# A change to a kernel

A Trainium2 kernel in raw Bass. Each change is traced through the code before it is run; then its result is given, and at the end why.

## The inputs

From the reference program:

~~~python
kernel_name = 'mk_gnn_resnorm_d4_gnn_r32_4a254e'
~~~

The reference program's inputs, by name, type and shape:

~~~text
x: float32 [3125, 64]
src: int32 [103125]
dst: int32 [103125]
edge_type_16: int32 [103125]
edge_weight: float32 [103125]
L0_gnn_weight: float32 [16, 64, 64]
L1_gnn_W: float32 [64, 128]
L1_gnn_b: float32 [64]
L3_gnn_fc_w: float32 [64, 384]
L3_gnn_bias: float32 [64]
L3_gnn_prelu_a: float32 []
~~~

## The kernel

This version passes the check below. Parts that the changes do not touch are left out, as marked.

~~~python
import concourse.bass as bass
import concourse.mybir as mybir
from contextlib import ExitStack
F32 = mybir.dt.float32
BF16 = mybir.dt.bfloat16
I32 = mybir.dt.int32
ALU = mybir.AluOpType
ACT = mybir.ActivationFunctionType
AX = mybir.AxisListType
P = 128
N = 3125
E = 103125
F = 64
RELS = 16
EPS = 1e-5
CH = -(-N // P)
LAST = N - (CH - 1) * P
TILES = -(-E // P)
TG = -(-TILES // P)
TP = TG * P
FULL_G = E // (P * P)
REST_T = (E - FULL_G * P * P) // P
REST_E = E - (FULL_G * P + REST_T) * P
WIN = 10
WC = WIN * CH
WS = WC + 2
TPW = 4
STEPS = CH
WPS = -(-CH * P // (STEPS * WIN))
WINS = STEPS * WPS
BLK = WPS * WIN
TPC = 35
GG = 7
XT = 8
XC = 16
RC = 3 * P
SLOTS = 4
SLOT = [j % 3 for j in range(WPS - 1)] + [3]
AFTER = [[] for _ in range(2)] + [list(range(TPC * j // (WPS - 2), TPC * (j + 1) // (WPS - 2))) for j in range(WPS - 2)]
DB = WPS - 2
assert TPC % GG == 0 and WPS % 3 == 1 and WINS + STEPS <= RC and TILES + XC + TPC < TP
YB = 4
GB = 3
GROUPS = -(-STEPS // GB)
GN = GB * BLK
LASTB = STEPS - (GROUPS - 1) * GB
COLS = STEPS * BLK
CG = 5
CI = CH // CG
SL = CI * BLK
D1 = F + 1
def build(nc, x_in, src_in, dst_in, type_in, weight_in, rel_w, l1_w, l1_b, fc_w, fc_b, prelu_a, out):
    with ExitStack() as ctx:
        def sb(name, shape, dt=F32):
            return ctx.enter_context(nc.sbuf_tensor(name, shape, dt))
        def sem(name):
            return ctx.enter_context(nc.semaphore(name))
        class Arena:
            def __init__(self, name, size):
                self.size, self.at = size, 0
                self.tensor = sb(name, [P, size // 4])
            def restart(self):
                self.at = 0
            def take(self, shape, dt=F32):
                count = 1
                for n in shape[1:]:
                    count *= n
                words = -(-count * (2 if dt == BF16 else 4) // 4)
                a = self.tensor[0:shape[0], self.at // 4:self.at // 4 + words]
                self.at += 4 * words
                assert self.at <= self.size, (self.at, self.size)
                a = a if dt == F32 else a.bitcast(dt)
                if len(shape) == 3:
                    a = a.rearrange("p (a b) -> p a b", b=shape[2])
                if len(shape) == 4:
                    a = a.rearrange("p (a b c) -> p a b c", b=shape[2], c=shape[3])
                if len(shape) == 5:
                    a = a.rearrange("p (a b c d) -> p a b c d", b=shape[2], c=shape[3], d=shape[4])
                return a
        prep = Arena("prep_then_blocks_then_ring", 2 * CG * GB * SL * 4 + P * 4)
        loop = Arena("loop_then_dense", 9 * CH * F * 4 + CH * 2 * F * 4 + 2 * 512 * 4)
        y_dram = nc.dram_tensor("rel_rows", (CH * P * RELS, F), F32, kind="Internal").ap()
        def matrix(name):
            return (nc.dram_tensor(name, (GROUPS - 1, CG, P, GB * SL), F32, kind="Internal").ap(),
                    nc.dram_tensor(name + "_last", (CG, P, LASTB * SL), F32, kind="Internal").ap())
        weights_t, counts_t = matrix("weights_t"), matrix("counts_t")
        range_dram = nc.dram_tensor("ranges", (6, P), F32, kind="Internal").ap()
        ident = sb("ident", [P, P])
        ident2 = sb("ident2", [P, F])
        iota_b = sb("iota_b", [P, 256], BF16)
        iota_f = sb("iota_f", [P, P])
        win_base = sb("win_base", [P, WINS])
        chunk_base = sb("chunk_base", [P, STEPS])
        tile_no = sb("tile_no", [P, TG])
        tile_left = sb("tile_left", [P, TG])
        wa2_t = sb("wa2_t", [P, F])
        wb_t = sb("wb_t", [F, F])
        fc_t = sb("fc_t", [P, 3, F])
        ones_row = sb("ones_row", [1, P])
        small = sb("small", [P, 2 * F + 1])
# ... lines 101 to 112 left out
        t_min = sb("t_min", [P, TG])
        t_max = sb("t_max", [P, TG])
# ... lines 115 to 118 left out
        first_dst = sb("first_dst", [P, RC])
        last_dst = sb("last_dst", [P, RC])
        range_red = sb("range_red", [P, 2, 3])
        range_t = sb("range_t", [6, P])
# ... lines 123 to 128 left out
        tab_lo = sb("tab_lo", [1, RC], I32)
        tab_ex = sb("tab_ex", [1, RC], I32)
        tab_cum = sb("tab_cum", [1, RC], I32)
        tab_any = sb("tab_any", [1, STEPS], I32)
        e_stage = sb("e_stage", [P, WPS, TPW * 3])
# ... lines 134 to 139 left out
        slots_end, loop.at = loop.at, 5 * TP * 4
# ... lines 141 to 146 left out
        loop.at = max(loop.at, slots_end)
# ... lines 148 to 154 left out
        gathered = sb("gathered", [P, TPC, D1])
        gid_stage = sb("gid_stage", [P, TPC], I32)
        x_gathered = sb("x_gathered", [P, XC, D1])
        x_gid_stage = sb("x_gid_stage", [P, XC], I32)
        accs = Arena("sums_then_product", max((2 * STEPS + 1) * D1, COLS) * 4)
        acc = accs.take([P, 1 + STEPS, D1])
        acc2 = accs.take([P, STEPS, D1])
        x0 = sb("x0", [P, CH, F])
        prep.restart()
        ring = prep.take([P, 2 * CG, GB * SL])
        y_t = accs.tensor[:, 0:COLS]
        loop.restart()
        ln_h, ln_c, ln_q, x1, x2, x3, u1, u2, u3 = [loop.take([P, CH, F]) for _ in range(9)]
        feats = loop.take([P, CH, 2, F])
        feats_t = loop.take([P, 2, 512])
        x1t = feats[0:F, :, :, :].rearrange("p c i f -> p (c i f)")
        ln_m = sb("ln_m", [P, 4, CH])
        ln_s = sb("ln_s", [P, 4, CH])
# ... lines 173 to 177 left out
        ps = ctx.enter_context(nc.psum_tensor("ps", [P, 8, 512], F32))
# ... lines 179 to 225 left out
        x_ids_staged = sem("x_ids_staged")
# ... lines 227 to 230 left out
        landed = [sem(f"slice_landed_{s}") for s in range(2 * CG)]
        slice_used = sem("slice_used")
        x_ready = sem("x_ready")
        sum_copied = sem("sum_copied")
        node_put = sem("node_put")
        node_free = sem("node_free")
        x1t_put = sem("x1t_put")
        x1t_copied = sem("x1t_copied")
        sq_in = sem("sq_in")
        sq_out = sem("sq_out")
# ... lines 241 to 243 left out
        ft_put = sem("ft_put")
        ft_copied = sem("ft_copied")
        fc_put = sem("fc_put")
        out_ready = sem("out_ready")
        out_stored = sem("out_stored")
        sp_passed = sem("sp_passed")
        pe_passed = sem("pe_passed")
        pool_passed = sem("pool_passed")
        dve_passed = sem("dve_passed")
        EDGE_ARRAYS = [(gid_f, e_gid), (lo_f, e_all[:, :, 0]), (key_f, e_all[:, :, 1]), (w_f, e_all[:, :, 2]), (dst_f, e_dst)]
        FLAT = "p a b -> p (a b)"
        def edges_view(dram):
            a = FULL_G * P * P
            b = a + REST_T * P
            return (dram[0:a].rearrange("(h p e) -> p h e", p=P, e=P),
                    dram[a:b].rearrange("(p e) -> p e", e=P),
                    dram[b:E].rearrange("(p e) -> p e", p=1))
        PRODUCTS = [(counts_t, x1), (weights_t, x2), (weights_t, x3), (weights_t, u1), (weights_t, u2), (weights_t, u3)]
        def general_tile(eng, lo, done, trip, size, width):
            return nc.s_assert_within(eng.snap(lo + done + trip * size), 0, TP - width, skip_runtime_bounds_check_because=
                                      "the trips end within one trip of the last real tile, which leaves room up to TP")
        def range_of(eng, table, n, most):
            return eng.value_load(table[0:1, bass.ds(n, 1)], min_val=0, max_val=most)
        block = ctx.enter_context(nc.Block())
        @block.sync
        def _(sp):
            sp.dma_start(x0[:, 0:CH - 1, :], x_in[0:(CH - 1) * P, :].rearrange("(c p) f -> p c f", p=P)).then_inc(x_loaded, 16)
            sp.wait_ge(x_tail_zero, 1)
            sp.dma_start(x0[0:LAST, CH - 1, :], x_in[(CH - 1) * P:N, :]).then_inc(x_loaded, 16)
            sp.dma_start(rel_sb[:, :, :], rel_w.rearrange("r i o -> i r o")).then_inc(rel_loaded, 16)
            for n, (dram, tile) in enumerate([(src_in, src_i), (dst_in, dst_i), (type_in, typ_i), (weight_in, w_f)]):
                whole, tiles, rest = edges_view(dram)
                sp.dma_start(tile[:, 0:FULL_G, :], whole).then_inc(main_loaded[n], 16)
                if n == 0:
                    sp.wait_ge(pads_set, 4)
                sp.dma_start(tile[0:REST_T, FULL_G, :], tiles).then_inc(main_loaded[n], 16)
                sp.dma_start(tile[REST_T:REST_T + 1, FULL_G, 0:REST_E], rest).then_inc(main_loaded[n], 16)
            sp.dma_start(l1_rows[:, 0, :], l1_w[:, 0:F]).then_inc(w_loaded, 16)
            sp.dma_start(l1_rows[:, 1, :], l1_w[:, 0:F]).then_inc(w_loaded, 16)
            sp.dma_start(l1_rows[:, 2, :], l1_w[:, F:2 * F]).then_inc(w_loaded, 16)
            sp.dma_start(fc_rows[:, :], fc_w).then_inc(w_loaded, 16)
            sp.dma_start(small_row[0:1, 0:F], l1_b.rearrange("(a n) -> a n", a=1)).then_inc(w_loaded, 16)
            sp.dma_start(small_row[0:1, F:2 * F], fc_b.rearrange("(a n) -> a n", a=1)).then_inc(w_loaded, 16)
            sp.dma_start(small_row[0:1, 2 * F:2 * F + 1], prelu_a.rearrange("(a n) -> a n", a=1)).then_inc(w_loaded, 16)
            sp.wait_ge(range_turned, 1)
            sp.dma_start(range_dram, range_t[:, :]).then_inc(range_stored, 16)
            sp.wait_ge(range_stored, 16)
            sp.dma_start(r_red[:, :, :], range_dram.rearrange("(o m b) p -> o m (b p)", o=1, m=2)).then_inc(range_back, 16)
            sp.sem_inc(blk_free, 2)
            views = [m[0].rearrange("g a p (b s) -> g b p a s", b=GB) for m in (weights_t, counts_t)]
            last_views = [m[1].rearrange("a p (b s) -> b p a s", b=LASTB) for m in (weights_t, counts_t)]
            def store(step, to):
                sp.wait_ge(win_out, WPS * step + WPS + 3)
                sp.sem_inc(sp_passed, 1)
                sp.wait_ge(step_done, step + 1)
                sp.sem_inc(sp_passed, 1)
                for m in range(2):
                    sp.dma_start(to[m], stage[:, bass.ds(step % 2, 1), m, :, :].rearrange("p o (a c) d -> p (o a) (c d)", a=CG)).then_inc(blk_stored, 16)
                sp.wait_ge(blk_stored, 32 * step + 32)
                sp.sem_inc(blk_free, 1)
            with sp.Fori(0, GROUPS - 1) as g:
                for b in range(GB):
                    store(g * GB + b, [view[g, b] for view in views])
            for b in range(LASTB):
                store((GROUPS - 1) * GB + b, [view[b] for view in last_views])
            def load(group, slice_, cg, n, blocks):
                sp.wait_ge(slice_used, CG * group + cg + 1)
                sp.dma_start(ring[:, n * CG + cg, 0:blocks * SL], slice_).then_inc(landed[n * CG + cg], 16)
            for k, (m, _) in enumerate(PRODUCTS):
                with sp.Fori(0, (GROUPS - 1) // 2) as it:
                    for j in range(2):
                        for cg in range(CG):
                            load(GROUPS * k + j + 2 * it, m[0][2 * it + j, cg], cg, (GROUPS * k + j) % 2, GB)
                for cg in range(CG):
                    load(GROUPS * k + GROUPS - 1, m[1][cg], cg, (GROUPS * k + GROUPS - 1) % 2, LASTB)
            sp.wait_ge(out_ready, 1)
            sp.dma_start(out[0:(CH - 1) * P, :].rearrange("(c p) f -> p c f", p=P), ln_h[:, 0:CH - 1, :]).then_inc(out_stored, 16)
            sp.dma_start(out[(CH - 1) * P:N, :], ln_h[0:LAST, CH - 1, :]).then_inc(out_stored, 16)
            sp.wait_ge(out_stored, 32)
        @block.gpsimd
        def _(pool):
            pool.memset(x0[:, CH - 1, :], 0.0).then_inc(x_tail_zero, 1)
            pool.memset(ident[:, :], 0.0).then_inc(consts_step, 1)
            pool.memset(ident2[:, :], 0.0).then_inc(consts_step, 1)
            pool.wait_ge(consts_step, 2)
            pool.affine_select(out=ident[:, :], in_=ident[:, :], compare_op=ALU.not_equal, fill=1.0, base=0,
                               pattern=[[-1, P]], channel_multiplier=1).then_inc(consts_made, 1)
            pool.affine_select(out=ident2[:, :], in_=ident2[:, :], compare_op=ALU.not_equal, fill=1.0, base=0,
                               pattern=[[-1, F]], channel_multiplier=1).then_inc(consts_step, 1)
            pool.wait_ge(consts_step, 3)
            pool.affine_select(out=ident2[:, :], in_=ident2[:, :], compare_op=ALU.not_equal, fill=1.0, base=-F,
                               pattern=[[-1, F]], channel_multiplier=1).then_inc(consts_made, 1)
            ok = dict(allow_small_or_imprecise_dtypes=True)
            for out_, pattern, base, mul in (
                    (iota_b[:, :], [[1, 256]], 0, 0), (iota_f[:, :], [[1, P]], 0, 0), (win_base[:, :], [[WC, WINS]], 0, 0),
                    (first_dst[:, 0:WINS], [[WIN, WINS]], 0, 0), (last_dst[:, 0:WINS], [[WIN, WINS]], WIN - 1, 0),
                    (first_dst[:, WINS:RC], [[P, RC - WINS]], 0, 0), (last_dst[:, WINS:RC], [[P, RC - WINS]], P - 1, 0),
                    (chunk_base[:, :], [[P, STEPS]], 0, 0), (tile_no[:, :], [[P, TG]], 1, 1), (tile_left[:, :], [[-P, TG]], TP, -1)):
                pool.iota(out_, pattern, base=base, channel_multiplier=mul, **ok).then_inc(consts_made, 1)
            pool.memset(x_gathered[:, :, :], 1.0).then_inc(consts_step, 1)
            pool.memset(gathered[:, :, :], 1.0).then_inc(consts_step, 1)
            pool.memset(acc2[:, :, :], 0.0).then_inc(consts_made, 1)
            pool.memset(ones_row[:, :], 1.0).then_inc(consts_made, 1)
            pool.wait_ge(consts_step, 5)
            pool.wait_ge(tables_ready, 1)
            for b in range(YB):
                pool.wait_ge(y_stored[b], 16 * ((CH + YB - 1 - b) // YB))
            with pool.Fori(0, STEPS) as i:
                lo = range_of(pool, tab_lo, WINS + i, TP - TPC)
                for g in range(TPC // GG):
                    pool.wait_ge(rel_done, TPC * i + GG * g + GG)
                    pool.tensor_copy(gid_stage[:, GG * g:GG * g + GG], e_gid[:, bass.ds(lo + GG * g, GG)]).then_inc(ids_staged, 1)
                    pool.wait_ge(ids_staged, TPC // GG * i + g + 1)
                    pool.sem_inc(pool_passed, 1)
                    for s in range(GG * g, GG * g + GG):
                        pool.indirect_dma_start(
                            out=gathered[:, s, 0:F], out_offset=None, in_=y_dram[:, :],
                            in_offset=bass.IndirectOffsetOnAxis(ap=gid_stage[:, s:s + 1], axis=0)).then_inc(row_landed[s], 16)
                ex = range_of(pool, tab_ex, WINS + i, TP // XC)
                with pool.If(ex > 0):
                    cum = range_of(pool, tab_cum, WINS + i, STEPS * TP // XC)
                    with pool.Fori(0, ex) as trip:
                        pool.wait_ge(xd_done, cum + trip + 1)
                        pool.tensor_copy(x_gid_stage[:, :], e_gid[:, bass.ds(general_tile(pool, lo, TPC, trip, XC, XC), XC)]).then_inc(x_ids_staged, 1)
                        pool.wait_ge(x_ids_staged, cum + trip + 1)
                        pool.sem_inc(pool_passed, 1)
                        for q in range(XC):
                            pool.indirect_dma_start(
                                out=x_gathered[:, q, 0:F], out_offset=None, in_=y_dram[:, :],
                                in_offset=bass.IndirectOffsetOnAxis(ap=x_gid_stage[:, q:q + 1], axis=0)).then_inc(x_row_landed[q], 16)
        @block.scalar
        def _(act):
# ... lines 376 to 396 left out
            def stage_window(n, slot):
                lo = range_of(act, tab_lo, n, TP - TPC)
                act.copy(e_stage[:, slot, :].rearrange("p (t k) -> p t k", k=3), e_all[:, bass.ds(lo, TPW), :]).then_inc(staged, 1)
            def put_out(n, j, turn):
                act.wait_ge(win_done, n + 4)
                act.copy(stage[:, bass.ds(turn, 1), :, :, j * WIN:(j + 1) * WIN].rearrange("p o m c d -> p (o m c) d"),
                         ps[:, SLOT[j], 0:2 * WC].rearrange("p (m d c) -> p m c d", m=2, c=CH)).then_inc(win_out, 1)
# ... lines 404 to 420 left out
            def sums(k):
                for_group = lambda gg, g, n, width: (
                    act.wait_ge(slice_used, CG * (gg + 1) + 2 * CG),
                    act.copy(y_t[:, bass.ds(g * GN, width)], ps[:, n, 0:width]).then_inc(sum_copied, 1))
                if k:
                    act.wait_ge(node_put, k)
                with act.Fori(0, (GROUPS - 1) // 2) as it:
                    for j in range(2):
                        for_group(GROUPS * k + j + 2 * it, 2 * it + j, (GROUPS * k + j) % 2, GN)
                g = GROUPS - 1
                act.wait_ge(slice_used, CG * (GROUPS * k + g + 1) + 2 * CG)
                act.copy(y_t[:, g * GN:g * GN + LASTB * BLK], ps[:, (GROUPS * k + g) % 2, 0:LASTB * BLK]).then_inc(sum_copied, 1)
            def norm(n):
                act.wait_ge(sq_in, n + 1)
                act.activation(ln_q[:, :, :], ln_c[:, :, :], ACT.Square).then_inc(sq_out, 1)
                act.wait_ge(var_in, n + 1)
                act.activation(ln_d[:, n, :], ln_v[:, n, :], ACT.Sqrt).then_inc(sd_out, 1)
            norm(0)
            act.wait_ge(x_ready, 1)
            act.sem_inc(sum_copied, 2)
            for q in range(-(-CH // 4)):
                n = min(4, CH - 4 * q) * P
                act.wait_ge(x1t_put, q + 1)
                act.copy(x1t[:, 512 * q:512 * q + n], ps[0:F, 4 + q % 2, 0:n]).then_inc(x1t_copied, 1)
            sums(0)
            norm(1)
            sums(1)
            norm(2)
            for k in range(2, 6):
                sums(k)
            for j in range(3):
                for q in range(-(-CH // 4)):
# ... lines 453 to 455 left out
                    if u >= 2:
                        act.wait_ge(fc_put, u - 1)
                    act.copy(feats_t[:, u % 2, 0:n], ps[:, 4 + u % 2, 0:n]).then_inc(ft_copied, 1)
            norm(3)
        @block.vector
        def _(v):
            steps = [0]
            def link(ins):
                steps[0] += 1
                ins.then_inc(dve_step, 1)
                v.wait_ge(dve_step, steps[0])
# ... lines 467 to 601 left out
            v.wait_ge(win_out, WINS + 3)
            v.wait_ge(win_done, WINS + 3)
            v.wait_ge(blk_free, STEPS + 2)
            def bcast(m):
                return m.unsqueeze(2).to_broadcast([P, CH, F])
            def norm(n, x_out):
                link(v.tensor_reduce(ln_s[:, n, :], ln_h[:, :, :], axis=AX.X, op=ALU.add))
                link(v.tensor_scalar(ln_m[:, n, :], ln_s[:, n, :], 1.0 / F, None, ALU.mult))
                if n:
                    v.wait_ge(sq_out, n)
                v.tensor_tensor(ln_c[:, :, :], ln_h[:, :, :], bcast(ln_m[:, n, :]), ALU.subtract).then_inc(sq_in, 1)
                v.wait_ge(sq_out, n + 1)
                link(v.tensor_reduce(ln_s[:, n, :], ln_q[:, :, :], axis=AX.X, op=ALU.add))
                v.tensor_scalar(ln_v[:, n, :], ln_s[:, n, :], 1.0 / F, EPS, ALU.mult, ALU.add).then_inc(var_in, 1)
                v.wait_ge(sd_out, n + 1)
                link(v.reciprocal(ln_r[:, n, :], ln_d[:, n, :]))
                return v.tensor_tensor(x_out[:, :, :], ln_c[:, :, :], bcast(ln_r[:, n, :]), ALU.mult)
# ... lines 619 to 623 left out
            norm(0, x1).then_inc(x_ready, 1)
            v.wait_ge(node_put, 1)
            v.wait_ge(x_ready, 1)
            link(v.tensor_tensor(ln_h[:, :, :], node_sums, bcast(rdeg[:, :]), ALU.mult))
            own = [ps[:, b, :].rearrange("p (c f) -> p c f", f=F) for b in (6, 7, 0, 1)]
# ... lines 629 to 632 left out
            v.tensor_tensor(ln_q[:, :, :], ln_c[:, :, :], small[:, 0:F].unsqueeze(1).to_broadcast([P, CH, F]), ALU.add).then_inc(node_free, 1)
            v.wait_ge(node_free, 1)
            link(v.tensor_tensor(ln_h[:, :, :], ln_h[:, :, :], ln_q[:, :, :], ALU.add))
            norm(1, x2).then_inc(x_ready, 1)
            v.wait_ge(node_put, 2)
            v.wait_ge(x_ready, 2)
            v.tensor_tensor(ln_h[:, :, :], node_sums, x2[:, :, :], ALU.add).then_inc(node_free, 1)
            v.wait_ge(node_free, 2)
            norm(2, x3).then_inc(x_ready, 1)
            u4 = ln_h
            for k, u in ((2, u1), (3, u2), (4, u3), (5, u4)):
                v.wait_ge(node_put, k + 1)
                if k == 2:
                    v.wait_ge(x_ready, 3)
                v.tensor_copy(u[:, :, :], node_sums).then_inc(x_ready, 1)
            v.wait_ge(x_ready, 7)
            pairs = [(None, (u1, u2)), ((u2, u4), (u2, u1)), ((u3, u2), (u4, u3))]
            for j, pair in enumerate(pairs):
                if j:
                    v.wait_ge(ft_put, 7 * j)
                for i, ab in enumerate(pair):
                    if ab is None:
                        last = v.tensor_copy(feats[:, :, i, :], u4[:, :, :])
                    else:
                        tmp = (ln_c, ln_q)[i]
                        link(v.tensor_tensor(tmp[:, :, :], ab[0][:, :, :], ab[1][:, :, :], ALU.subtract))
                        last = v.scalar_tensor_tensor(out=feats[:, :, i, :], in0=tmp[:, :, :], scalar=-1.0, in1=tmp[:, :, :], op0=ALU.mult, op1=ALU.max)
# ... lines 660 to 663 left out
            for i, b in enumerate(fc_sums):
                n = min(8, CH - 8 * i)
                last = v.tensor_tensor(ln_c[:, 8 * i:8 * i + n, :], b[:, 0:n, :], small[:, F:2 * F].unsqueeze(1).to_broadcast([P, n, F]), ALU.add)
            link(last)
            v.tensor_scalar(feats[:, :, 0, :], ln_c[:, :, :], 0.0, small[:, 2 * F:2 * F + 1], ALU.min, ALU.mult)
            link(v.scalar_tensor_tensor(out=ln_q[:, :, :], in0=ln_c[:, :, :], scalar=0.0, in1=x3[:, :, :], op0=ALU.max, op1=ALU.add))
            link(v.tensor_tensor(ln_h[:, :, :], ln_q[:, :, :], feats[:, :, 0, :], ALU.add))
            link(norm(3, x1))
            v.tensor_copy(ln_h[:, :, :], x1[:, :, :]).then_inc(out_ready, 1)
        @block.tensor
        def _(pe):
            def transposed(x, put, copied, wait_first):
                for q in range(-(-CH // 4)):
                    if q >= 2:
                        pe.wait_ge(copied, q - 1)
                    for c in range(4 * q, min(4 * q + 4, CH)):
                        last = pe.transpose(ps[0:F, 4 + q % 2, P * (c % 4):P * (c % 4) + P], x[:, c, :], ident[:, :])
                    last.then_inc(put, 1)
# ... lines 682 to 768 left out
            pe.wait_ge(x_ready, 1)
            transposed(x1, x1t_put, x1t_copied, None)
            pe.sem_inc(slice_used, 2 * CG)
            def column_group(gg, use, n, x, blocks):
                pe.wait_ge(sum_copied, gg + 1)
                for cg in range(CG):
                    pe.wait_ge(landed[n * CG + cg], use * 16 + 16)
                    m = ring[:, n * CG + cg, :].rearrange("p (b c d) -> p b c d", b=GB, d=BLK)
                    for ci in range(CI):
                        c = cg * CI + ci
                        o = ps[F * (c % 2):F * (c % 2) + F, n, 0:blocks * BLK].rearrange("p (b d) -> p b d", d=BLK)
                        last = pe.matmul(o, x[:, c, :], m[:, 0:blocks, ci, :], start=(c < 2), stop=(c >= CH - 2))
                    last.then_inc(slice_used, 1)
            def product(k, x, rhs, per):
                with pe.Fori(0, (GROUPS - 1) // 2) as it:
                    for j in range(2):
                        gg = GROUPS * k + j
                        column_group(gg + 2 * it, gg // 2 + it, gg % 2, x, GB)
                gg = GROUPS * k + GROUPS - 1
                column_group(gg, gg // 2, gg % 2, x, LASTB)
                pe.wait_ge(sum_copied, GROUPS * (k + 1) + 2)
                for c in range(CH):
                    last = pe.matmul(ps[:, 2 + c // 8, F * (c % 8):F * (c % 8) + F], y_t[:, c * P:c * P + P], rhs, start=True, stop=True)
                return last
            for k, (_, x) in enumerate(PRODUCTS):
                if k:
                    pe.wait_ge(x_ready, k + 1)
                last = product(k, x, wa2_t[:, :] if k == 0 else ident2[:, :], None)
                if k == 0:
                    pe.wait_ge(x1t_copied, -(-CH // 4))
                    for c in range(CH):
                        b = (6, 7, 0, 1)[c // 8]
                        last = pe.matmul(ps[:, b, F * (c % 8):F * (c % 8) + F], x1t[:, c * P:c * P + P], wb_t[:, :], start=True, stop=True)
                last.then_inc(node_put, 1)
                if k == 0:
                    pe.wait_ge(node_free, 1)
            for j in range(3):
                pe.wait_ge(feats_ready, j + 1)
                for q in range(-(-CH // 4)):
# ... lines 808 to 811 left out
                    for c in chunks:
                        last = pe.transpose(ps[:, 4 + u % 2, P * (c % 4):P * (c % 4) + P], feats[:, c, :, :].rearrange(FLAT), ident[:, :])
                    last.then_inc(ft_put, 1)
                    pe.wait_ge(ft_copied, u + 1)
                    for c in chunks:
# ... lines 817 to 819 left out
_INS = [("x", "x"), ("src", "src"), ("dst", "dst"), ("edge_type_16", "type"), ("edge_weight", "weight"),
        ("L0_gnn_weight", "rel_w"), ("L1_gnn_W", "l1_w"), ("L1_gnn_b", "l1_b"), ("L3_gnn_fc_w", "fc_w"),
        ("L3_gnn_bias", "fc_b"), ("L3_gnn_prelu_a", "prelu_a")]
def kernel(**inputs):
# ... lines 824 to 829 left out
    for name, short in _INS:
# ... lines 831 to 834 left out
        args.append(nc.dram_tensor(short, a.shape, _mybir.dt.from_np(a.dtype), kind="ExternalInput").ap())
    out = nc.dram_tensor("out", (N, F), F32, kind="ExternalOutput").ap()
# ... lines 837 to 840 left out
~~~

## The check

Each version is built for the chip and then run in the instruction-level simulator with its race detector on. The run must end, and the outputs must be finite and agree with the reference within bounds. A version can fail by a data race, a semaphore race, a deadlock, NaN or inf, wrong values, a read of memory that it has not written, or a refusal by the build. The simulator fills memory that was never written with NaN and refuses most reads of bytes that still belong to an earlier tile.

## Change 1, to the kernel above

~~~diff
--- before.py
+++ after.py
@@ -32,7 +32,7 @@
 TPC = 35
 GG = 7
 XT = 8
-XC = 16
+XC = 8
 RC = 3 * P
 SLOTS = 4
 SLOT = [j % 3 for j in range(WPS - 1)] + [3]
@@ -48,6 +48,11 @@
 CG = 5
 CI = CH // CG
 SL = CI * BLK
+RES = 3
+ORDER = [3, 0, 4, 1, 5, 2, 6, 7, 8]
+BANK = [0, 1] * ((GROUPS - 1) // 2) + [6]
+STREAMED = [p for p, g in enumerate(ORDER) if g >= RES]
+assert GROUPS % 2 == 1 and ORDER[-1] == GROUPS - 1
 D1 = F + 1
 def build(nc, x_in, src_in, dst_in, type_in, weight_in, rel_w, l1_w, l1_b, fc_w, fc_b, prelu_a, out):
     with ExitStack() as ctx:
@@ -55,12 +60,11 @@
             return ctx.enter_context(nc.sbuf_tensor(name, shape, dt))
         def sem(name):
             return ctx.enter_context(nc.semaphore(name))
-        class Arena:
-            def __init__(self, name, size):
-                self.size, self.at = size, 0
-                self.tensor = sb(name, [P, size // 4])
+        class Part:
+            def __init__(self, whole, start, end):
+                self.tensor, self.start, self.at, self.size = whole.tensor, start, start, end
             def restart(self):
-                self.at = 0
+                self.at = self.start
             def take(self, shape, dt=F32):
                 count = 1
                 for n in shape[1:]:
@@ -77,8 +81,14 @@
                 if len(shape) == 5:
                     a = a.rearrange("p (a b c d) -> p a b c d", b=shape[2], c=shape[3], d=shape[4])
                 return a
-        prep = Arena("prep_then_blocks_then_ring", 2 * CG * GB * SL * 4 + P * 4)
-        loop = Arena("loop_then_dense", 9 * CH * F * 4 + CH * 2 * F * 4 + 2 * 512 * 4)
+        class Arena(Part):
+            def __init__(self, name, size):
+                self.start, self.at, self.size = 0, 0, size
+                self.tensor = sb(name, [P, size // 4])
+        slice_bytes, node_bytes = GB * SL * 4, CH * F * 4
+        body = Arena("body", (1 + RES) * CG * slice_bytes + 5 * node_bytes)
+        PREP = 74336
+        prep, loop = Part(body, 0, PREP), Part(body, PREP, body.size)
         y_dram = nc.dram_tensor("rel_rows", (CH * P * RELS, F), F32, kind="Internal").ap()
         def matrix(name):
             return (nc.dram_tensor(name, (GROUPS - 1, CG, P, GB * SL), F32, kind="Internal").ap(),
@@ -87,16 +97,9 @@
         range_dram = nc.dram_tensor("ranges", (6, P), F32, kind="Internal").ap()
         ident = sb("ident", [P, P])
         ident2 = sb("ident2", [P, F])
-        iota_b = sb("iota_b", [P, 256], BF16)
-        iota_f = sb("iota_f", [P, P])
-        win_base = sb("win_base", [P, WINS])
-        chunk_base = sb("chunk_base", [P, STEPS])
-        tile_no = sb("tile_no", [P, TG])
-        tile_left = sb("tile_left", [P, TG])
         wa2_t = sb("wa2_t", [P, F])
         wb_t = sb("wb_t", [F, F])
         fc_t = sb("fc_t", [P, 3, F])
-        ones_row = sb("ones_row", [1, P])
         small = sb("small", [P, 2 * F + 1])
         src_i = prep.take([P, TG, P], I32)
         dst_i = prep.take([P, TG, P], I32)
@@ -110,34 +113,31 @@
         gid_f = prep.take([P, TG, P])
         scr_f = prep.take([P, TG, P])
         scr2_f = prep.take([P, TG, P])
-        t_min = sb("t_min", [P, TG])
-        t_max = sb("t_max", [P, TG])
         has_a = prep.tensor[:, 0:TG * RC].rearrange("p (a b) -> p a b", b=RC)
         assert RC <= 3 * P
         has = prep.take([P, TG, RC])
         best = prep.take([P, 2, 2, RC])
-        first_dst = sb("first_dst", [P, RC])
-        last_dst = sb("last_dst", [P, RC])
-        range_red = sb("range_red", [P, 2, 3])
-        range_t = sb("range_t", [6, P])
+        tile_no = prep.take([P, TG])
+        tile_left = prep.take([P, TG])
+        t_min = prep.take([P, TG])
+        t_max = prep.take([P, TG])
+        first_dst = prep.take([P, RC])
+        last_dst = prep.take([P, RC])
+        range_red = prep.take([P, 2, 3])
+        range_t = prep.take([6, P])
         e_all = loop.take([P, TP, 3])
         e_dst = loop.take([P, TP])
         e_gid = loop.take([P, TP], I32)
         r_red = prep.take([1, 2, RC])
         r_a, r_lo, r_k, r_ex, r_zero, r_cum = [prep.take([1, RC]) for _ in range(6)]
         r_ki = prep.take([1, RC], I32)
-        tab_lo = sb("tab_lo", [1, RC], I32)
-        tab_ex = sb("tab_ex", [1, RC], I32)
-        tab_cum = sb("tab_cum", [1, RC], I32)
-        tab_any = sb("tab_any", [1, STEPS], I32)
-        e_stage = sb("e_stage", [P, WPS, TPW * 3])
         sel_f = loop.take([P, SLOTS, TPW, P])
         sel_b = loop.take([P, SLOTS, TPW, P], BF16)
         key_b = loop.take([P, SLOTS, TPW, WS], BF16)
         key_w = loop.take([P, SLOTS, TPW, WC])
         dst_stage = loop.take([P, TPC])
         dsel = loop.take([P, TPC, P])
-        slots_end, loop.at = loop.at, 5 * TP * 4
+        slots_end, loop.at = loop.at, loop.start + 5 * TP * 4
         xt = loop.take([F, CH * P])
         rel_sb = loop.take([F, RELS, F])
         l1_rows = loop.take([F, 3, F])
@@ -152,22 +152,42 @@
         x_key_b = prep.take([P, XT, WS], BF16)
         x_key_w = prep.take([P, XT, WS])
         x_dsel = prep.take([P, XC, P])
-        gathered = sb("gathered", [P, TPC, D1])
-        gid_stage = sb("gid_stage", [P, TPC], I32)
-        x_gathered = sb("x_gathered", [P, XC, D1])
-        x_gid_stage = sb("x_gid_stage", [P, XC], I32)
-        accs = Arena("sums_then_product", max((2 * STEPS + 1) * D1, COLS) * 4)
-        acc = accs.take([P, 1 + STEPS, D1])
-        acc2 = accs.take([P, STEPS, D1])
+        gathered = loop.take([P, TPC, D1])
+        x_gathered = loop.take([P, XC, D1])
+        iota_b = loop.take([P, 256], BF16)
+        iota_f = loop.take([P, P])
+        win_base = loop.take([P, WINS])
+        chunk_base = loop.take([P, STEPS])
+        ones_row = loop.take([1, P])
+        tab_lo = loop.take([1, RC], I32)
+        tab_ex = loop.take([1, RC], I32)
+        tab_cum = loop.take([1, RC], I32)
+        tab_any = loop.take([1, STEPS], I32)
+        e_stage = loop.take([P, WPS, TPW * 3])
+        gid_stage = loop.take([P, TPC], I32)
+        x_gid_stage = loop.take([P, XC], I32)
+        acc = loop.take([P, 1 + STEPS, D1])
+        acc2 = loop.take([P, STEPS, D1])
         x0 = sb("x0", [P, CH, F])
-        prep.restart()
-        ring = prep.take([P, 2 * CG, GB * SL])
-        y_t = accs.tensor[:, 0:COLS]
-        loop.restart()
-        ln_h, ln_c, ln_q, x1, x2, x3, u1, u2, u3 = [loop.take([P, CH, F]) for _ in range(9)]
-        feats = loop.take([P, CH, 2, F])
-        feats_t = loop.take([P, 2, 512])
-        x1t = feats[0:F, :, :, :].rearrange("p c i f -> p (c i f)")
+        y_t = sb("y_t", [P, COLS])
+        body.restart()
+        ring = body.take([P, CG, GB * SL])
+        resident_start = body.at
+        resident = body.take([P, RES * CG, GB * SL])
+        cur = body.take([P, CH, F])
+        kept = body.take([P, 4, CH, F])
+        x3, u1, u2, u3 = [kept[:, k, :, :] for k in range(4)]
+        ln_h, x1, ln_c = x0, u1, u3
+        body.at = resident_start
+        x1t = body.take([F, CH * P])
+        body.at = resident_start
+        feats = body.take([P, 2, CH, 2, F])
+        feats_t = body.take([P, 2, 512])
+        diffs = body.take([P, 2, CH, F])
+        fc_out = body.take([P, CH, F])
+        fc_neg = body.take([P, CH, F])
+        fc_sum = body.take([P, CH, F])
+        result = body.take([P, CH, F])
         ln_m = sb("ln_m", [P, 4, CH])
         ln_s = sb("ln_s", [P, 4, CH])
         ln_v = sb("ln_v", [P, 4, CH])
@@ -223,15 +243,19 @@
         dsel_ready = sem("dsel_ready")
         rel_done = sem("rel_done")
         rel_out = sem("rel_out")
+        pe_through = sem("pe_through")
+        pool_through = sem("pool_through")
         x_ids_staged = sem("x_ids_staged")
         x_row_landed = [sem(f"x_row_landed_{s}") for s in range(XC)]
         xd_ready = sem("xd_ready")
         xd_done = sem("xd_done")
         xd_added = sem("xd_added")
-        landed = [sem(f"slice_landed_{s}") for s in range(2 * CG)]
+        landed = [sem(f"slice_landed_{s}") for s in range(CG)]
+        resident_landed = [sem(f"resident_landed_{r}") for r in range(RES)]
         slice_used = sem("slice_used")
         x_ready = sem("x_ready")
         sum_copied = sem("sum_copied")
+        cur_kept = sem("cur_kept")
         node_put = sem("node_put")
         node_free = sem("node_free")
         x1t_put = sem("x1t_put")
@@ -258,7 +282,7 @@
             return (dram[0:a].rearrange("(h p e) -> p h e", p=P, e=P),
                     dram[a:b].rearrange("(p e) -> p e", e=P),
                     dram[b:E].rearrange("(p e) -> p e", p=1))
-        PRODUCTS = [(counts_t, x1), (weights_t, x2), (weights_t, x3), (weights_t, u1), (weights_t, u2), (weights_t, u3)]
+        KP = 6
         def general_tile(eng, lo, done, trip, size, width):
             return nc.s_assert_within(eng.snap(lo + done + trip * size), 0, TP - width, skip_runtime_bounds_check_because=
                                       "the trips end within one trip of the last real tile, which leaves room up to TP")
@@ -306,19 +330,33 @@
                     store(g * GB + b, [view[g, b] for view in views])
             for b in range(LASTB):
                 store((GROUPS - 1) * GB + b, [view[b] for view in last_views])
-            def load(group, slice_, cg, n, blocks):
-                sp.wait_ge(slice_used, CG * group + cg + 1)
-                sp.dma_start(ring[:, n * CG + cg, 0:blocks * SL], slice_).then_inc(landed[n * CG + cg], 16)
-            for k, (m, _) in enumerate(PRODUCTS):
-                with sp.Fori(0, (GROUPS - 1) // 2) as it:
-                    for j in range(2):
+            def load(m, g, used):
+                for cg in range(CG):
+                    sp.wait_ge(slice_used, CG * used + cg + 1)
+                    if isinstance(g, int) and g == GROUPS - 1:
+                        sp.dma_start(ring[:, cg, 0:LASTB * SL], m[1][cg]).then_inc(landed[cg], 16)
+                    else:
+                        sp.dma_start(ring[:, cg, :], m[0][g, cg]).then_inc(landed[cg], 16)
+            with sp.Fori(0, GROUPS - 1) as g:
+                load(counts_t, g, g)
+            load(counts_t, GROUPS - 1, GROUPS - 1)
+            def load_product(k, keep):
+                used = GROUPS * k
+                for p, g in enumerate(ORDER):
+                    if p in STREAMED:
+                        load(weights_t, g, used)
+                        used = GROUPS * k + p + 1
+                    elif keep:
+                        if g == 0:
+                            sp.wait_ge(node_put, 1)
                         for cg in range(CG):
-                            load(GROUPS * k + j + 2 * it, m[0][2 * it + j, cg], cg, (GROUPS * k + j) % 2, GB)
-                for cg in range(CG):
-                    load(GROUPS * k + GROUPS - 1, m[1][cg], cg, (GROUPS * k + GROUPS - 1) % 2, LASTB)
+                            sp.dma_start(resident[:, CG * g + cg, :], weights_t[0][g, cg]).then_inc(resident_landed[g], 16)
+            load_product(1, True)
+            with sp.Fori(2, KP) as k:
+                load_product(k, False)
             sp.wait_ge(out_ready, 1)
-            sp.dma_start(out[0:(CH - 1) * P, :].rearrange("(c p) f -> p c f", p=P), ln_h[:, 0:CH - 1, :]).then_inc(out_stored, 16)
-            sp.dma_start(out[(CH - 1) * P:N, :], ln_h[0:LAST, CH - 1, :]).then_inc(out_stored, 16)
+            sp.dma_start(out[0:(CH - 1) * P, :].rearrange("(c p) f -> p c f", p=P), result[:, 0:CH - 1, :]).then_inc(out_stored, 16)
+            sp.dma_start(out[(CH - 1) * P:N, :], result[0:LAST, CH - 1, :]).then_inc(out_stored, 16)
             sp.wait_ge(out_stored, 32)
         @block.gpsimd
         def _(pool):
@@ -371,6 +409,8 @@
                             pool.indirect_dma_start(
                                 out=x_gathered[:, q, 0:F], out_offset=None, in_=y_dram[:, :],
                                 in_offset=bass.IndirectOffsetOnAxis(ap=x_gid_stage[:, q:q + 1], axis=0)).then_inc(x_row_landed[q], 16)
+                pool.sem_inc(pool_passed, 1)
+            pool.sem_inc(pool_through, 1)
         @block.scalar
         def _(act):
             for q in range(-(-CH // 4)):
@@ -418,36 +458,36 @@
                     if j:
                         put_out(n - 1, j - 1, turn)
                 put_out(WPS * i + WPS - 1, WPS - 1, turn)
-            def sums(k):
-                for_group = lambda gg, g, n, width: (
-                    act.wait_ge(slice_used, CG * (gg + 1) + 2 * CG),
-                    act.copy(y_t[:, bass.ds(g * GN, width)], ps[:, n, 0:width]).then_inc(sum_copied, 1))
-                if k:
-                    act.wait_ge(node_put, k)
-                with act.Fori(0, (GROUPS - 1) // 2) as it:
-                    for j in range(2):
-                        for_group(GROUPS * k + j + 2 * it, 2 * it + j, (GROUPS * k + j) % 2, GN)
-                g = GROUPS - 1
-                act.wait_ge(slice_used, CG * (GROUPS * k + g + 1) + 2 * CG)
-                act.copy(y_t[:, g * GN:g * GN + LASTB * BLK], ps[:, (GROUPS * k + g) % 2, 0:LASTB * BLK]).then_inc(sum_copied, 1)
-            def norm(n):
+            def sums(gg, p, g, width=GN):
+                act.wait_ge(slice_used, CG * (gg + 1) + CG)
+                act.copy(y_t[:, bass.ds(g * GN, width)], ps[:, BANK[p], 0:width]).then_inc(sum_copied, 1)
+            def product(k):
+                act.wait_ge(node_put, k)
+                for p, g in enumerate(ORDER):
+                    sums(GROUPS * k + p, p, g, LASTB * BLK if g == GROUPS - 1 else GN)
+            def norm(n, squares):
                 act.wait_ge(sq_in, n + 1)
-                act.activation(ln_q[:, :, :], ln_c[:, :, :], ACT.Square).then_inc(sq_out, 1)
+                act.activation(squares[:, :, :], ln_c[:, :, :], ACT.Square).then_inc(sq_out, 1)
                 act.wait_ge(var_in, n + 1)
                 act.activation(ln_d[:, n, :], ln_v[:, n, :], ACT.Sqrt).then_inc(sd_out, 1)
-            norm(0)
+            norm(0, x1)
             act.wait_ge(x_ready, 1)
             act.sem_inc(sum_copied, 2)
             for q in range(-(-CH // 4)):
                 n = min(4, CH - 4 * q) * P
                 act.wait_ge(x1t_put, q + 1)
                 act.copy(x1t[:, 512 * q:512 * q + n], ps[0:F, 4 + q % 2, 0:n]).then_inc(x1t_copied, 1)
-            sums(0)
-            norm(1)
-            sums(1)
-            norm(2)
-            for k in range(2, 6):
-                sums(k)
+            with act.Fori(0, (GROUPS - 1) // 2) as it:
+                for p in range(2):
+                    sums(2 * it + p, p, 2 * it + p)
+            sums(GROUPS - 1, GROUPS - 1, GROUPS - 1, LASTB * BLK)
+            norm(1, cur)
+            product(1)
+            norm(2, cur)
+            with act.Fori(2, KP) as k:
+                act.wait_ge(x_ready, k + 1)
+                act.copy(kept[:, bass.ds(k - 2, 1), :, :].rearrange("p o c f -> p (o c f)"), cur[:, :, :].rearrange(FLAT)).then_inc(cur_kept, 1)
+                product(k)
             for j in range(3):
                 for q in range(-(-CH // 4)):
                     n = min(4, CH - 4 * q) * P
@@ -456,7 +496,7 @@
                     if u >= 2:
                         act.wait_ge(fc_put, u - 1)
                     act.copy(feats_t[:, u % 2, 0:n], ps[:, 4 + u % 2, 0:n]).then_inc(ft_copied, 1)
-            norm(3)
+            norm(3, fc_sum)
         @block.vector
         def _(v):
             steps = [0]
@@ -602,16 +642,16 @@
             v.wait_ge(win_out, WINS + 3)
             v.wait_ge(win_done, WINS + 3)
             v.wait_ge(blk_free, STEPS + 2)
+            v.wait_ge(pe_through, 1)
+            v.wait_ge(pool_through, 1)
             def bcast(m):
                 return m.unsqueeze(2).to_broadcast([P, CH, F])
-            def norm(n, x_out):
+            def norm(n, squares, x_out):
                 link(v.tensor_reduce(ln_s[:, n, :], ln_h[:, :, :], axis=AX.X, op=ALU.add))
                 link(v.tensor_scalar(ln_m[:, n, :], ln_s[:, n, :], 1.0 / F, None, ALU.mult))
-                if n:
-                    v.wait_ge(sq_out, n)
                 v.tensor_tensor(ln_c[:, :, :], ln_h[:, :, :], bcast(ln_m[:, n, :]), ALU.subtract).then_inc(sq_in, 1)
                 v.wait_ge(sq_out, n + 1)
-                link(v.tensor_reduce(ln_s[:, n, :], ln_q[:, :, :], axis=AX.X, op=ALU.add))
+                link(v.tensor_reduce(ln_s[:, n, :], squares[:, :, :], axis=AX.X, op=ALU.add))
                 v.tensor_scalar(ln_v[:, n, :], ln_s[:, n, :], 1.0 / F, EPS, ALU.mult, ALU.add).then_inc(var_in, 1)
                 v.wait_ge(sd_out, n + 1)
                 link(v.reciprocal(ln_r[:, n, :], ln_d[:, n, :]))
@@ -621,7 +661,7 @@
             v.tensor_scalar(deg[:, :], acc[:, 1:1 + CH, F], 1.0, None, ALU.max)
             link(v.tensor_tensor(ln_h[:, :, :], x0[:, :, :], acc[:, 1:1 + CH, 0:F], ALU.add))
             v.reciprocal(rdeg[:, :], deg[:, :])
-            norm(0, x1).then_inc(x_ready, 1)
+            norm(0, x1, x1).then_inc(x_ready, 1)
             v.wait_ge(node_put, 1)
             v.wait_ge(x_ready, 1)
             link(v.tensor_tensor(ln_h[:, :, :], node_sums, bcast(rdeg[:, :]), ALU.mult))
@@ -630,46 +670,45 @@
                 n = min(8, CH - 8 * i)
                 last = v.tensor_tensor(ln_c[:, 8 * i:8 * i + n, :], b[:, 0:n, :], x1[:, 8 * i:8 * i + n, :], ALU.add)
             link(last)
-            v.tensor_tensor(ln_q[:, :, :], ln_c[:, :, :], small[:, 0:F].unsqueeze(1).to_broadcast([P, CH, F]), ALU.add).then_inc(node_free, 1)
+            v.tensor_tensor(cur[:, :, :], ln_c[:, :, :], small[:, 0:F].unsqueeze(1).to_broadcast([P, CH, F]), ALU.add).then_inc(node_free, 1)
             v.wait_ge(node_free, 1)
-            link(v.tensor_tensor(ln_h[:, :, :], ln_h[:, :, :], ln_q[:, :, :], ALU.add))
-            norm(1, x2).then_inc(x_ready, 1)
+            link(v.tensor_tensor(ln_h[:, :, :], ln_h[:, :, :], cur[:, :, :], ALU.add))
+            norm(1, cur, cur).then_inc(x_ready, 1)
             v.wait_ge(node_put, 2)
             v.wait_ge(x_ready, 2)
-            v.tensor_tensor(ln_h[:, :, :], node_sums, x2[:, :, :], ALU.add).then_inc(node_free, 1)
+            v.tensor_tensor(ln_h[:, :, :], node_sums, cur[:, :, :], ALU.add).then_inc(node_free, 1)
             v.wait_ge(node_free, 2)
-            norm(2, x3).then_inc(x_ready, 1)
-            u4 = ln_h
-            for k, u in ((2, u1), (3, u2), (4, u3), (5, u4)):
+            norm(2, cur, cur).then_inc(x_ready, 1)
+            for k in range(2, KP):
                 v.wait_ge(node_put, k + 1)
+                v.wait_ge(cur_kept, k - 1)
                 if k == 2:
                     v.wait_ge(x_ready, 3)
-                v.tensor_copy(u[:, :, :], node_sums).then_inc(x_ready, 1)
+                v.tensor_copy(cur[:, :, :], node_sums).then_inc(x_ready, 1)
             v.wait_ge(x_ready, 7)
+            u4 = cur
             pairs = [(None, (u1, u2)), ((u2, u4), (u2, u1)), ((u3, u2), (u4, u3))]
             for j, pair in enumerate(pairs):
-                if j:
-                    v.wait_ge(ft_put, 7 * j)
+                if j >= 2:
+                    v.wait_ge(ft_put, 7 * (j - 1))
                 for i, ab in enumerate(pair):
                     if ab is None:
-                        last = v.tensor_copy(feats[:, :, i, :], u4[:, :, :])
+                        last = v.tensor_copy(feats[:, j % 2, :, i, :], u4[:, :, :])
                     else:
-                        tmp = (ln_c, ln_q)[i]
-                        link(v.tensor_tensor(tmp[:, :, :], ab[0][:, :, :], ab[1][:, :, :], ALU.subtract))
-                        last = v.scalar_tensor_tensor(out=feats[:, :, i, :], in0=tmp[:, :, :], scalar=-1.0, in1=tmp[:, :, :], op0=ALU.mult, op1=ALU.max)
+                        link(v.tensor_tensor(diffs[:, i, :, :], ab[0][:, :, :], ab[1][:, :, :], ALU.subtract))
+                        last = v.scalar_tensor_tensor(out=feats[:, j % 2, :, i, :], in0=diffs[:, i, :, :], scalar=-1.0, in1=diffs[:, i, :, :], op0=ALU.mult, op1=ALU.max)
                 last.then_inc(feats_ready, 1)
             v.wait_ge(fc_put, 21)
             v.wait_ge(feats_ready, 3)
             fc_sums = [ps[:, b, :].rearrange("p (c f) -> p c f", f=F) for b in (0, 1, 2, 3)]
             for i, b in enumerate(fc_sums):
                 n = min(8, CH - 8 * i)
-                last = v.tensor_tensor(ln_c[:, 8 * i:8 * i + n, :], b[:, 0:n, :], small[:, F:2 * F].unsqueeze(1).to_broadcast([P, n, F]), ALU.add)
+                last = v.tensor_tensor(fc_out[:, 8 * i:8 * i + n, :], b[:, 0:n, :], small[:, F:2 * F].unsqueeze(1).to_broadcast([P, n, F]), ALU.add)
             link(last)
-            v.tensor_scalar(feats[:, :, 0, :], ln_c[:, :, :], 0.0, small[:, 2 * F:2 * F + 1], ALU.min, ALU.mult)
-            link(v.scalar_tensor_tensor(out=ln_q[:, :, :], in0=ln_c[:, :, :], scalar=0.0, in1=x3[:, :, :], op0=ALU.max, op1=ALU.add))
-            link(v.tensor_tensor(ln_h[:, :, :], ln_q[:, :, :], feats[:, :, 0, :], ALU.add))
-            link(norm(3, x1))
-            v.tensor_copy(ln_h[:, :, :], x1[:, :, :]).then_inc(out_ready, 1)
+            v.tensor_scalar(fc_neg[:, :, :], fc_out[:, :, :], 0.0, small[:, 2 * F:2 * F + 1], ALU.min, ALU.mult)
+            link(v.scalar_tensor_tensor(out=fc_sum[:, :, :], in0=fc_out[:, :, :], scalar=0.0, in1=x3[:, :, :], op0=ALU.max, op1=ALU.add))
+            link(v.tensor_tensor(ln_h[:, :, :], fc_sum[:, :, :], fc_neg[:, :, :], ALU.add))
+            norm(3, fc_sum, result).then_inc(out_ready, 1)
         @block.tensor
         def _(pe):
             def transposed(x, put, copied, wait_first):
@@ -766,42 +805,47 @@
                             last = pe.matmul(ps[:, 7, 0:D1], x_dsel[:, q, :], x_gathered[:, q, :], start=(q == 0), stop=(q == XC - 1))
                         last.then_inc(xd_done, 1)
                 pe.sem_inc(pe_passed, 1)
+            pe.sem_inc(pe_through, 1)
             pe.wait_ge(x_ready, 1)
             transposed(x1, x1t_put, x1t_copied, None)
-            pe.sem_inc(slice_used, 2 * CG)
-            def column_group(gg, use, n, x, blocks):
+            pe.sem_inc(slice_used, CG)
+            def column_group(gg, p, x, slices, blocks, landed_by):
                 pe.wait_ge(sum_copied, gg + 1)
                 for cg in range(CG):
-                    pe.wait_ge(landed[n * CG + cg], use * 16 + 16)
-                    m = ring[:, n * CG + cg, :].rearrange("p (b c d) -> p b c d", b=GB, d=BLK)
+                    landed_by(cg)
+                    m = slices[:, cg, :].rearrange("p (b c d) -> p b c d", b=GB, d=BLK)
                     for ci in range(CI):
                         c = cg * CI + ci
-                        o = ps[F * (c % 2):F * (c % 2) + F, n, 0:blocks * BLK].rearrange("p (b d) -> p b d", d=BLK)
+                        o = ps[F * (c % 2):F * (c % 2) + F, BANK[p], 0:blocks * BLK].rearrange("p (b d) -> p b d", d=BLK)
                         last = pe.matmul(o, x[:, c, :], m[:, 0:blocks, ci, :], start=(c < 2), stop=(c >= CH - 2))
                     last.then_inc(slice_used, 1)
-            def product(k, x, rhs, per):
-                with pe.Fori(0, (GROUPS - 1) // 2) as it:
-                    for j in range(2):
-                        gg = GROUPS * k + j
-                        column_group(gg + 2 * it, gg // 2 + it, gg % 2, x, GB)
-                gg = GROUPS * k + GROUPS - 1
-                column_group(gg, gg // 2, gg % 2, x, LASTB)
+            def streamed(use):
+                return lambda cg: pe.wait_ge(landed[cg], 16 * use + 16)
+            def by_nodes(k, rhs):
                 pe.wait_ge(sum_copied, GROUPS * (k + 1) + 2)
                 for c in range(CH):
                     last = pe.matmul(ps[:, 2 + c // 8, F * (c % 8):F * (c % 8) + F], y_t[:, c * P:c * P + P], rhs, start=True, stop=True)
                 return last
-            for k, (_, x) in enumerate(PRODUCTS):
-                if k:
-                    pe.wait_ge(x_ready, k + 1)
-                last = product(k, x, wa2_t[:, :] if k == 0 else ident2[:, :], None)
-                if k == 0:
-                    pe.wait_ge(x1t_copied, -(-CH // 4))
-                    for c in range(CH):
-                        b = (6, 7, 0, 1)[c // 8]
-                        last = pe.matmul(ps[:, b, F * (c % 8):F * (c % 8) + F], x1t[:, c * P:c * P + P], wb_t[:, :], start=True, stop=True)
-                last.then_inc(node_put, 1)
-                if k == 0:
-                    pe.wait_ge(node_free, 1)
+            with pe.Fori(0, (GROUPS - 1) // 2) as it:
+                for p in range(2):
+                    column_group(2 * it + p, p, x1, ring, GB, streamed(2 * it + p))
+            column_group(GROUPS - 1, GROUPS - 1, x1, ring, LASTB, streamed(GROUPS - 1))
+            by_nodes(0, wa2_t[:, :])
+            pe.wait_ge(x1t_copied, -(-CH // 4))
+            for c in range(CH):
+                b = (6, 7, 0, 1)[c // 8]
+                last = pe.matmul(ps[:, b, F * (c % 8):F * (c % 8) + F], x1t[:, c * P:c * P + P], wb_t[:, :], start=True, stop=True)
+            last.then_inc(node_put, 1)
+            with pe.Fori(1, KP) as k:
+                pe.wait_ge(x_ready, k + 1)
+                for p, g in enumerate(ORDER):
+                    gg = GROUPS * k + p
+                    if p in STREAMED:
+                        column_group(gg, p, cur, ring, LASTB if g == GROUPS - 1 else GB, streamed(GROUPS + len(STREAMED) * (k - 1) + STREAMED.index(p)))
+                    else:
+                        column_group(gg, p, cur, resident[:, CG * g:CG * g + CG, :], GB,
+                                     lambda cg: pe.wait_ge(resident_landed[g], 16 * CG) if cg == 0 else None)
+                by_nodes(k, ident2[:, :]).then_inc(node_put, 1)
             for j in range(3):
                 pe.wait_ge(feats_ready, j + 1)
                 for q in range(-(-CH // 4)):
@@ -810,7 +854,7 @@
                         pe.wait_ge(ft_copied, u - 1)
                     chunks = range(4 * q, min(4 * q + 4, CH))
                     for c in chunks:
-                        last = pe.transpose(ps[:, 4 + u % 2, P * (c % 4):P * (c % 4) + P], feats[:, c, :, :].rearrange(FLAT), ident[:, :])
+                        last = pe.transpose(ps[:, 4 + u % 2, P * (c % 4):P * (c % 4) + P], feats[:, j % 2, c, :, :].rearrange(FLAT), ident[:, :])
                     last.then_inc(ft_put, 1)
                     pe.wait_ge(ft_copied, u + 1)
                     for c in chunks:
~~~

### Trace

1. The diff in order.
   - Constants: `XC` 16 to 8; new `RES`, `ORDER`, `BANK`, `STREAMED`.
   - `Arena`/`Part`: one `body`, split into `prep` and `loop`. Iotas, tables, gathers, sums and staging move inside; `y_t` stands alone.
   - Ring halves to 5 slices. New `resident`, `cur`, `kept`, and aliases for `x1t`, `feats`, `ln_h`, `x1`, `ln_c`.
   - Semaphores: `pe_through`, `pool_through`, `resident_landed`, `cur_kept`.
   - SP loads follow `ORDER`, with resident slices loaded once. Pool gains an increment per step.
   - ACT `sums`, `norm` and the copies to `kept`. DVE norms, dense tail, double `feats`. PE column groups in a loop over k, bank 6 for the last group.

2. Numbers: CH=25, STEPS=25, WPS=13, BLK=130, GROUPS=9, GN=390, LASTB=1, SL=650, slice 7800 B, node 6400 B, TG=7, TP=896, RC=384. `body` = 20*7800+5*6400 = 188000. Second life: ring 0..39000, resident ..156000, cur ..162400, kept ..188000. It fits exactly.

3. SBUF total: body 188000, y_t 13000, x0 6400, ident 512, ident2 256, wa2_t 256, wb_t 256, fc_t 768, small 516, five ln arrays 2000, deg and rdeg about 200. That is 212164; with 32-byte rounding about 212352. The Trainium skill (SBUF) gives 224 KiB less 16 KiB, about 208 KiB. About 500 bytes remain.

4. Does `prep` fit 74336? Second phase: stage 2*2*25*130*4=52000, x_key_b 4032, x_key_w 8064, x_dsel 4096. Two selector buffers, 4096 and 2048, would make exactly 74336, so the constant looks measured. First phase: has 10752, best 6144, moved items 3720, r_red 3072, six rows 9216, r_ki 1536, together 34440, plus arrays of 3584 each. Eleven give 73864 and fit; twelve give 77448 and would trip the assert. Lines 103 to 109 are left out, so the number is not settled from the print. This stays a build risk.

5. `loop` has 113664. Up to dsel 72332; gathered 9100, x_gathered 2080, iotas, bases and ones_row 2936, tables 4708, e_stage and ids 796, acc 6760, acc2 6500: 105212. It fits if the hidden preparation branch is not longer. The moved tensors are taken after `max(loop.at, slots_end)`, so early memsets and iotas hit no live loop data.

6. Overlay at the phase change. acc lies at 166288..173048, x1 at 168800..175200. The first writer of x1 is ACT's square, behind `sq_in`, which follows the linked add that reads acc. DVE waits for `blk_free`, `pe_through` and `pool_through` before x_ready, so stage and the tables are dead; its waits on `rel_done` and `xd_done` cover the matmuls that read gathered and x_dsel. ACT's table loads precede its last `win_out`. Closed.

7. Ring: PE adds 5 at the start, and group gg leaves 5+5(gg+1). Load g=0 needs cg+1, present. g=1 needs 6+cg, reached when slice cg of group 0 is used. Product 1, p=0: 46+cg, which is group 8's slice cg. p=2: used=10, 51+cg, group 9's slice cg. k=2, p=0: 91+cg, group 17's. Every reload names the very use it must follow.

8. `landed[cg]`: nine count loads, then six per product; `STREAMED`=[0,2,4,6,7,8]. k=1 p=0 uses 9, wait 160; k=5 p=8 uses 9+24+5=38, wait 624, total 39*16=624. `resident_landed[g]` takes five DMAs, and the wait is for all 80, so partial completions cannot satisfy it.

9. Does the first resident load overwrite x1t at 39000..51800? That is g=0, and SP waits `node_put` 1, after the x1t matmuls. PE needs nothing from SP for that beyond loads issued before this wait, so no cycle. g=1 and g=2 come later on SP.

10. Banks: `sum_copied` starts at 2, and group gg waits gg+1, meaning gg-2 is copied. p=6 and next p=0 both use bank 0; at gg=9 the wait 10 covers gg=7, hence gg=6. Bank 6 has nine groups between uses. `own` uses 6, 7, 0, 1 after `sum_copied` 11. The removed `node_free` wait: PE's k=1 waits `x_ready` 2, which DVE raises after reading all those banks. `by_nodes` on banks 2..5 likewise follows x_ready k+1. The skill's PSUM bank × quadrant collision rule is met. `start=(c < 2)` still opens each partition half once.

11. y_t: ACT waits `node_put` k before overwriting; PE waits `sum_copied` 9(k+1)+2 before reading. `bass.ds(g * GN, width)` puts each reordered group in its place; the last is 3120..3250.

12. cur and kept: k=2, ACT waits x_ready 3, copies to kept[0]=x3, cur_kept 1. DVE waits node_put 3 and cur_kept 1, then writes cur, x_ready 4. k=3 writes u1 over x1, dead since node_put 1 and DVE's add. k=5: u3 over ln_c, last read before x_ready 3; DVE waits cur_kept 4, then reads all kept arrays after it. u4 is the final cur. No hole.

13. Norms: squares in x1 or cur are reduced under `link` before the result goes over them. In norm 1 cur is read under a link first; in norm 2 PE finished with cur at node_put 2. The dropped `sq_out` wait repeats one made at the end of the previous norm. ln_h = x0: PE reads of x0 precede pe_through.

14. Dense tail: feats through result end at 107096, inside resident, first written after x_ready 7 and node_put 6. feats buffer 0 is rewritten at j=2 after ft_put 7, all of j=0's transposes. diffs[0] at j=2 follows its j=1 read by a linked op; diffs[1]'s read precedes the linked write of diffs[0]. fc_sum is read under link before ACT squares into it. result goes out by `out_ready`.

15. XC=8: 806+8+35 < 896, ex up to 112, cum bounds use XC. The pool's extra `pool_passed` increment has no printed waiter. The DVE block is partly hidden, so its use of XC is taken as symbolic.

16. Weighing: no failure follows from printed lines. The riskiest new access is the resident DMA over x1t, closed by `sp.wait_ge(node_put, 1)`. The main doubt is the build's space assert in step 4. The forecast is a pass.

Verdict before the run: it passes the check (chance of passing: 77 in 100).

### Result

The version passed the check.

## Why change 1 passed

A near version failed with a data race:

~~~text
RaceCondition: Single-core race (core 0)
WRITE(body) without proper synchronization with prior op READ(body) which is Pool_sequencer instruction #2684, but this WRITE is only synchronized with Pool_sequencer instructions through #2682.
Prior Instruction I-738 :  PL TensorLoad out=[R[Pool_tmp_load_body_731]] in=[dt.int32@body_set:R[Pool_tmp_736][[47000, 1], [1, 1]], dt.int32@body_set:R[Pool_tpb_base_hi][[47000, 1], [1, 1]]] 
Current Instruction I-1828 : ACT TensorCopy out=[dt.float32@body_set:R[Activation_tmp_1837][[47000, 128], [1, 1600]]] in=[dt.float32@body_set+39000:[[47000, 128], [1, 1600]]]  update:S[cur_kept]++1
~~~

From that version to this one:

~~~diff
--- before.py
+++ after.py
@@ -244,4 +244,6 @@
         rel_done = sem("rel_done")
         rel_out = sem("rel_out")
+        pe_through = sem("pe_through")
+        pool_through = sem("pool_through")
         x_ids_staged = sem("x_ids_staged")
         x_row_landed = [sem(f"x_row_landed_{s}") for s in range(XC)]
@@ -408,4 +410,6 @@
                                 out=x_gathered[:, q, 0:F], out_offset=None, in_=y_dram[:, :],
                                 in_offset=bass.IndirectOffsetOnAxis(ap=x_gid_stage[:, q:q + 1], axis=0)).then_inc(x_row_landed[q], 16)
+                pool.sem_inc(pool_passed, 1)
+            pool.sem_inc(pool_through, 1)
         @block.scalar
         def _(act):
@@ -639,4 +643,6 @@
             v.wait_ge(win_done, WINS + 3)
             v.wait_ge(blk_free, STEPS + 2)
+            v.wait_ge(pe_through, 1)
+            v.wait_ge(pool_through, 1)
             def bcast(m):
                 return m.unsqueeze(2).to_broadcast([P, CH, F])
@@ -800,4 +806,5 @@
                         last.then_inc(xd_done, 1)
                 pe.sem_inc(pe_passed, 1)
+            pe.sem_inc(pe_through, 1)
             pe.wait_ge(x_ready, 1)
             transposed(x1, x1t_put, x1t_copied, None)
~~~

The move of `tab_lo`, `tab_ex` and `tab_cum` into `body` was the easiest place to break. By the printed sizes, and if the partly hidden preparation branch is the shorter one, `tab_ex` lies at bytes 162320 to 163856. `kept[0]` begins at 162400, so the first copy with `cur_kept` lands on the entries that Pool reads at `WINS + i`.

In the Pool loop, the `tab_lo` load is followed by a `pool.sem_inc(pool_passed, 1)` for each group. In the near version the `tab_ex` load is followed by one only inside `pool.If(ex > 0)`. In the near version, with `ex` 0 in the last step, Pool signalled nothing after that load. The message names a Pool TensorLoad of `body` (#2684), with ordering only through #2682, against the ACT copy with `cur_kept`. That it was the `tab_ex` load is likely: the message prints a register address, not the table.

The rule comes from the message: a write must be ordered after a sequencer's earlier read of the same bytes. Here `pool.sem_inc(pool_through, 1)` follows all the loads, `v.wait_ge(pool_through, 1)` precedes the norms, and ACT's `act.wait_ge(x_ready, k + 1)` follows from them. `pe_through` does the same for PE; its removal alone was not run. Whether the near version would go wrong on a chip was also not run.

The trace in hindsight. The forecast was right. Step 6 decided it: it named the tables among the overlaid data and `pool_through` among the waits. The last step ranked the resident DMA over `x1t` as riskiest instead, though the near run shows the table reads were the place that broke.
Step 10, "Bank 6 has nine groups between uses": groups 8 and 17 use it, so eight lie between, and the `x1t` matmuls also write bank 6.
Step 13, the dropped wait repeats one "made at the end of the previous norm": `v.wait_ge(sq_out, n + 1)` stands mid-norm, before the reduce of the squares.
Steps 3, 4, 5, 6 (ACT's table loads, DVE's `rel_done` and `xd_done` waits) and 15 leaned on left-out lines. The pass settles the build's space assert for `PREP` and the SBUF total of step 3.

To carry over. When tables read by `value_load` move into memory that is reused later, check that each engine reading them signals after its last load on every branch, including a skipped `If`, and that the first overwriting instruction is ordered behind that signal.
